# A change to a kernel

A Trainium2 kernel in Tile. Each change is traced through the code before it is run; then its result is given, and at the end why.

## The inputs

From the reference program:

~~~python
kernel_name = 'mk_seq_postln_d1_jaxref_r8_93a8d7'
~~~

The reference program's inputs, by name, type and shape:

~~~text
L0_attn_hidden_states: float32 [2, 512, 512]
L0_attn_Wq: float32 [512, 4096]
L0_attn_bq: float32 [4096]
L0_attn_Wk: float32 [512, 1024]
L0_attn_bk: float32 [1024]
L0_attn_Wv: float32 [512, 1024]
L0_attn_bv: float32 [1024]
L0_attn_Wo: float32 [4096, 512]
L0_attn_bo: float32 [512]
L0_ffn_W_base: float32 [512, 512]
L0_ffn_b_base: float32 [512]
L0_ffn_lora_A: float32 [16, 8, 512]
L0_ffn_lora_B: float32 [16, 512, 8]
L0_ffn_router_W: float32 [16, 512]
L0_ffn_router_b: float32 [16]
L0_ffn_domain_prior: float32 [16]
L0_ffn_active: int32 [4]
~~~

## The kernel

This version passes the check below. Lines that stand in the diff are not repeated here, as marked.

~~~python
from contextlib import ExitStack
import concourse.bass as bass
import concourse.tile as tile
from concourse import mybir
from concourse.bass import ds, ts
from concourse.masks import make_identity
from concourse._compat import with_exitstack
F32 = mybir.dt.float32
I32 = mybir.dt.int32
AF = mybir.ActivationFunctionType
ALU = mybir.AluOpType
AX = mybir.AxisListType
P = 128
H = 32
G = 8
R = H // G
D = 128
HALF = D // 2
THETA = 10000.0
MASKED = -3.0e38
LN_EPS = 1e-5
PRIOR_EPS = 1e-12
SCALING = 2.0
@with_exitstack
def postln_layer_kernel(
    ctx: ExitStack,
    tc: tile.TileContext,
    x: bass.AP,
    Wq: bass.AP,
    bq: bass.AP,
    Wk: bass.AP,
    bk: bass.AP,
    Wv: bass.AP,
    bv: bass.AP,
    Wo: bass.AP,
    bo: bass.AP,
    W_base: bass.AP,
    b_base: bass.AP,
    lora_A: bass.AP,
    lora_B: bass.AP,
    router_W: bass.AP,
    router_b: bass.AP,
    domain_prior: bass.AP,
    active: bass.AP,
    rope: bass.AP,
    out: bass.AP,
):
    nc = tc.nc
    B, S, HID = x.shape
    NT = B * S // P
    TPB = S // P
    KC = HID // P
    E_TOT, RK, _ = lora_A.shape
    O = W_base.shape[0]
    OC = O // P
    EA = active.shape[0]
    EAR = EA * RK
    NU = G * B
    BJ = O // P
    BLK = 32
    QB = P // BLK
    UNIT = S // BLK
    VG = 2
    VN = VG * D
    SCALE = 1.0 / float(D) ** 0.5
    xf = x.flatten_outer_dims()
    outf = out.flatten_outer_dims()
    const = ctx.enter_context(tc.tile_pool(name="const", bufs=1))
    wow = ctx.enter_context(tc.tile_pool(name="wow", bufs=2))
    work = ctx.enter_context(tc.tile_pool(name="work", bufs=2))
    small = ctx.enter_context(tc.tile_pool(name="small", bufs=8))
# ... lines 72 to 84 stand in the diff
    ident = const.tile([P, P], F32, name="ident")
    maskw = const.tile([P, S], F32, name="maskw")
    eps_sb = const.tile([P, 1], F32, name="eps_sb")
    zt = [const.tile([P, QB, TPB - 1 + par, QB, BLK], F32, name=f"zt_{par}") for par in range(2)]
    proj_stack = ExitStack()
    proj = proj_stack.enter_context(tc.tile_pool(name="proj", bufs=1))
    wts = proj_stack.enter_context(tc.tile_pool(name="wts", bufs=2))
    xT = proj.tile([P, KC, B * S], F32, name="xT")
    xs = proj.tile([P, B, 4, KC // 2, S // 2], F32, name="xs")
    setup_stack = ExitStack()
    setup = setup_stack.enter_context(tc.tile_pool(name="setup", bufs=1))
    wqk = {}
    wos = {}
    wvs = {}
    def load_k(g):
# ... lines 100 to 121 stand in the diff
    make_identity(nc, ident)
    nc.gpsimd.memset(maskw, 0.0)
    tri = setup.tile([P, QB, BLK], F32, name="tri")
    nc.gpsimd.memset(tri, 0.0)
    nc.gpsimd.affine_select(
        out=tri, in_=tri, pattern=[[-BLK, QB], [-1, BLK]], compare_op=ALU.is_ge,
        fill=MASKED, base=0, channel_multiplier=1,
    )
    for r in range(QB):
        nc.gpsimd.tensor_copy(maskw[ts(r, BLK), S - BLK :], tri[ts(r, BLK), r, :])
    nc.gpsimd.memset(eps_sb, LN_EPS)
    for z in zt:
        nc.gpsimd.memset(z, 0.0)
    bqk = setup.tile([H + G, D], F32, name="bqk")
    nc.scalar.dma_start(out=bqk[:H, :], in_=bq.rearrange("(h d) -> h d", d=D))
    nc.scalar.dma_start(out=bqk[H:, :], in_=bk.rearrange("(h d) -> h d", d=D))
# ... lines 138 to 154 stand in the diff
    act_p = setup.tile([P, EA], I32, name="act_p")
    act2 = active.rearrange("(a o) -> a o", o=1)
    nc.gpsimd.dma_start(out=act_e, in_=act2)
    for a in range(EA):
        nc.gpsimd.dma_start(out=act_er[ts(a, RK), :], in_=active[a : a + 1].partition_broadcast(RK))
    nc.gpsimd.dma_start(out=act_p, in_=active.partition_broadcast(P))
    lane = setup.tile([P, 1], I32, name="lane")
    nc.gpsimd.iota(lane, pattern=[[0, 1]], base=0, channel_multiplier=1)
    a_act = setup.tile([EAR, HID], F32, name="a_act")
    r_act = setup.tile([EA, HID], F32, name="r_act")
    rb_act = setup.tile([EA, 1], F32, name="rb_act")
    pr_act = setup.tile([EA, 1], F32, name="pr_act")
    b_act = setup.tile([P, EA, BJ * RK], F32, name="b_act")
    def gather_experts():
        def non_negative(idx, n, m, name):
            lift = setup.tile([n, m], I32, name=f"lift_{name}")
            nc.vector.tensor_scalar(lift, idx, 0.0, float(E_TOT), ALU.is_lt, ALU.mult)
            full = setup.tile([n, m], I32, name=f"full_{name}")
            nc.vector.tensor_tensor(full, idx, lift, ALU.add)
            return full
        full_e = non_negative(act_e, EA, 1, "e")
        full_er = non_negative(act_er, EAR, 1, "er")
        full_p = non_negative(act_p, P, EA, "p")
        rank = setup.tile([EAR, 1], I32, name="rank")
        nc.vector.tensor_single_scalar(rank, lane[:EAR, :], RK - 1, op=ALU.bitwise_and)
        idx_a = setup.tile([EAR, 1], I32, name="idx_a")
        row_a = setup.tile([EAR, 1], I32, name="row_a")
        nc.vector.tensor_scalar(row_a, full_er, float(RK), None, ALU.mult)
        nc.vector.tensor_tensor(idx_a, row_a, rank, ALU.add)
        row_b = setup.tile([P, EA], I32, name="row_b")
        nc.vector.tensor_scalar(row_b, full_p, float(P), None, ALU.mult)
        idx_b = setup.tile([P, EA], I32, name="idx_b")
        nc.vector.tensor_tensor(idx_b, row_b, lane.to_broadcast([P, EA]), ALU.add)
        def gather(dst, src, idx):
            nc.gpsimd.indirect_dma_start(
                out=dst, out_offset=None, in_=src,
                in_offset=bass.IndirectOffsetOnAxis(ap=idx, axis=0),
            )
        gather(a_act, lora_A.rearrange("e r n -> (e r) n"), idx_a)
        gather(r_act, router_W, full_e)
        gather(rb_act, router_b.rearrange("(e o) -> e o", o=1), full_e)
        gather(pr_act, domain_prior.rearrange("(e o) -> e o", o=1), full_e)
        for a in range(EA):
            gather(b_act[:, a, :], lora_B.rearrange("e (p j) r -> (e p) (j r)", j=BJ), idx_b[:, a : a + 1])
    def transpose_token_tile(dst, src, pool, tag, copy):
        tp = pool.tile([P, KC, P], F32, tag=tag, name="tp")
        for c in range(KC):
            nc.tensor.transpose(tp[:, c, :], src[:, ts(c, P)], ident)
        copy(dst, tp)
# ... lines 204 to 221 stand in the diff
    pr = {}
    def prior_weights(step):
        if step == 0:
            pr_eps = setup.tile([EA, 1], F32, name="pr_eps")
            nc.vector.tensor_scalar(pr_eps, pr_act, PRIOR_EPS, None, ALU.add)
            pr["lp"] = setup.tile([EA, 1], F32, name="lp")
            nc.scalar.activation(pr["lp"], pr_eps, AF.Ln)
        elif step == 1:
            lpb = setup.tile([EA, 1], F32, name="lpb")
            nc.vector.tensor_tensor(lpb, pr["lp"], rb_act, ALU.add)
            ones = setup.tile([EA, P], F32, name="ones")
            nc.vector.memset(ones, 1.0)
# ... lines 234 to 240 stand in the diff
    qT = {}
    v_sb = {}
    ropes = {}
    psq = {}
    sc = {}
    nmax = {}
    ptile = {}
    rden = {}
    db = {}
    pT = {}
    psc = {}
    ctxT = {}
    pwo = {}
    def unit(u):
        return u // B, u % B
    parts = [(u, i) for u in range(NU) for i in ((2, 3, 0, 1) if u == NU - 1 else range(TPB))]
    def v_mm(gg, t, c, pool, tag):
# ... lines 258 to 267 stand in the diff
        nc.tensor.matmul(
            psq[key], lhsT=wt[:, c, cols], rhs=xT[:, c, ts(b, S)], start=(c == 0), stop=(c == KC - 1))
    def rope_step(key, bias_col, part, dst):
        q = psq[key]
# ... lines 272 to 278 stand in the diff
        elif part == 1:
            nc.vector.scalar_tensor_tensor(
                t2[lo, :], q[hi, :], b_ap[hi, :], rope_sb[hi, 1, :], ALU.add, ALU.mult)
        else:
            nc.vector.scalar_tensor_tensor(
                t2[hi, :], q[lo, :], b_ap[lo, :], rope_sb[lo, 1, :], ALU.add, ALU.mult)
            nc.gpsimd.tensor_tensor(
                dst, t1[:].rearrange("p (n s) -> p n s", s=BLK), t2[:].rearrange("p (n s) -> p n s", s=BLK), ALU.add)
    def k_mm(u, c):
        g, b = unit(u)
        proj_mm(("k", u), ps_k, "k", wqk["k", g], slice(0, D), b, c)
    def k_rope(u, part):
        if part == 0:
            kT[u] = work.tile([P, UNIT, BLK], F32, tag="kT", name=f"kT_{u}")
        rope_step(("k", u), H + unit(u)[0], part, kT[u])
    CH = KC // 2
    TH = S // 2
    ws = {}
    halves = {}
    def x_sums(b):
        bl = [[xT[:, CH * k : CH * (k + 1), b * S + a * TH : b * S + (a + 1) * TH] for a in range(2)] for k in range(2)]
        t1, t2, t3, t4 = (xs[:, b, k] for k in range(4))
        nc.vector.tensor_tensor(t1, bl[0][1], bl[0][0], ALU.subtract)
        nc.vector.tensor_tensor(t2, bl[1][1], t1, ALU.subtract)
# ... lines 303 to 316 stand in the diff
                ps, lhsT=wt[:, c, :], rhs=xt[:, c, :], start=start and c == 0, stop=c == CH - 1,
                skip_group_check=True)
    def q_products(u, k, step):
        g, b = unit(u)
# ... lines 321 to 342 stand in the diff
    def q_sum(u, k, step):
        key = u, k
# ... lines 345 to 351 stand in the diff
            nc.scalar.copy(psq["q", u, 2 * k + 1][:, :TH], z["qx"])
        else:
            nc.vector.tensor_tensor(psq["q", u, 2 * k][:, TH:], z["qy"], z["u2"], ALU.add)
    def q_rope(u, r, part):
        if r == 1 and part == 0:
            qT[u] = work.tile([P, UNIT, R, BLK], F32, tag="qT", name=f"qT_{u}")
        rope_step(("q", u, r), unit(u)[0] * R + r, part, qT[u][:, :, r, :])
    def width(s):
        p, n = divmod(s, QB)
        return p, n, (parts[p][1] * QB + n + 1) * BLK
    def score(s):
        p, n, w = width(s)
        u, i = parts[p]
        sc[s] = ps_sc.tile([P, S], F32, tag="sc", name="sc")
        nc.tensor.matmul(
            sc[s][:, :w], lhsT=qT[u][:, i * QB + n].rearrange("p r s -> p (r s)"),
            rhs=kT[u][:].rearrange("p n s -> p (n s)")[:, :w], start=True, stop=True)
    def masked_max(s):
        w = width(s)[2]
        nmax[s] = small.tile([P, 1], F32, tag="nmax", name="nmax")
        nc.vector.tensor_tensor_reduce(
            sc[s][:, :w], sc[s][:, :w], maskw[:, S - w :], -SCALE, -MASKED, ALU.add, ALU.min, nmax[s])
    def exponentials(s):
        w = width(s)[2]
        ptile[s] = work.tile([P, S], F32, tag="p", name=f"p_{s}", bufs=4)
        rden[s] = small.tile([P, 1], F32, tag="den", name="den")
        nc.scalar.activation(
            ptile[s][:, :w], sc[s][:, :w], AF.Exp, bias=nmax[s], scale=-1.0, accum_out=rden[s])
    def reciprocals(s):
        nc.vector.reciprocal(rden[s], rden[s])
    def normalise(s):
        w = width(s)[2]
        nc.scalar.activation(ptile[s][:, :w], ptile[s][:, :w], AF.Copy, scale=rden[s])
    def blocks_transposed(s):
        p, n, w = width(s)
        i = parts[p][1]
        z, last = zt[i % 2], TPB - 2 + i % 2
        if i:
            nc.vector.transpose(
                z[:, :, last - i : last, n, :].rearrange("p q j s -> p j q s"), ptile[s][:, : i * P])
        nc.vector.transpose(z[:, : n + 1, last, n, :], ptile[s][:, i * P : w])
    def blocks_out(p):
        i = parts[p][1]
        z, last = zt[i % 2], TPB - 2 + i % 2
        db[p] = dram.tile([QB, BLK, R, (i + 1) * P], F32, tag=f"db{i}", name=f"db_{p}")
        for r in range(R):
            nc.sync.dma_start(
                out=db[p][:, :, r, :].rearrange("q t x -> t q x"),
                in_=z[ts(r, BLK), :, last - i : last + 1].rearrange("t q j n s -> t q (j n s)"))
    def blocks_in(p):
        i = parts[p][1]
        pT[p] = work.tile([P, R, (TPB - 1 + i % 2) * P], F32, tag=f"pT{i % 2}", name=f"pT_{p}", bufs=1)
        nc.sync.dma_start(out=pT[p][:, :, : (i + 1) * P], in_=db[p][:].rearrange("q t r x -> (q t) r x"))
    def weigh(p, j):
        u, i = parts[p]
        g, b = unit(u)
        if j == 0:
            psc[p] = ps_ctx.tile([P, R, P], F32, tag="ctx", name="pc")
        nc.tensor.matmul(
# ... lines 411 to 424 stand in the diff
        nc.vector.tensor_tensor(x_sb[:, t, :], pwo[p], x_sb[:, t, :], ALU.add)
    class Norm:
        def __init__(self, pool, n, name):
            self.mv = pool.tile([P, n, 2], F32, name=f"mv_{name}")
            self.rstd = pool.tile([P, n], F32, name=f"rstd_{name}")
            self.pool = pool
        def stats(self, i, src):
            st = self.pool.tile([P, 6], F32, tag="st", name="st", bufs=2)
            nc.vector.bn_stats(st, src)
            nc.vector.bn_aggr(self.mv[:, i, :], st)
        def root(self, lo, hi):
            nc.scalar.activation(self.rstd[:, lo:hi], self.mv[:, lo:hi, 1], AF.Sqrt, bias=eps_sb)
            nc.vector.reciprocal(self.rstd[:, lo:hi], self.rstd[:, lo:hi])
        def apply(self, i, src):
            nc.vector.tensor_scalar(
                src, src, self.mv[:, i, 0:1], self.rstd[:, i : i + 1], ALU.subtract, ALU.mult)
    class Ffn:
        def __init__(self, name, tiles, pool):
            self.name, self.pool, self.n = name, pool, len(tiles)
            self.where = tiles
            self.tiles = [x_sb[:, t, :] for t in tiles]
            self.norm1 = Norm(pool, self.n, f"a{name}")
            self.norm2 = Norm(pool, self.n, f"f{name}")
            self.xT, self.py, self.y = {}, {}, {}
        def own(self, shape, name):
            return self.pool.tile(shape, F32, name=f"{name}_{self.name}")
        def centre(self, i):
            self.norm1.apply(i, self.tiles[i])
        def transpose(self, i, pool, tag):
            self.xT[i] = self.pool.tile([P, KC, P], F32, tag=f"x1T{self.where[i] % TPB}", name=f"x1T_{self.where[i]}")
            transpose_token_tile(self.xT[i], self.tiles[i], pool, tag, nc.scalar.copy)
        def route(self, i):
            if i == 0:
                self.zl = ps_k.tile([P, self.n, EAR + EA], F32, tag="k", name="zl")
            for c in range(KC):
                nc.tensor.matmul(
                    self.zl[:, i, :], lhsT=self.xT[i][:, c, :], rhs=arT[:, c, :],
                    start=(c == 0), stop=(c == KC - 1))
        def logits(self):
            n = self.n
            self.lg = self.own([P, n, EA], "lg")
            lp_all = lp_bc.unsqueeze(1).to_broadcast([P, n, EA])
            nc.vector.tensor_tensor(self.lg, self.zl[:, :, EAR:], lp_all, ALU.add)
            nmx = self.own([P, n], "nmx")
            nc.vector.tensor_reduce(nmx, self.lg, AX.X, ALU.max, negate=True)
            nc.vector.tensor_tensor(
                self.lg, self.lg, nmx.unsqueeze(2).to_broadcast([P, n, EA]), ALU.add)
        def alphas(self):
            n = self.n
            al = self.own([P, n, EA], "al")
            nc.scalar.activation(al, self.lg, AF.Exp)
            sm = self.own([P, n], "sm")
            nc.vector.tensor_reduce(sm, al, AX.X, ALU.add)
            nc.vector.reciprocal(sm, sm)
            nc.vector.tensor_scalar(sm, sm, SCALING, None, ALU.mult)
            nc.vector.tensor_tensor(al, al, sm.unsqueeze(2).to_broadcast([P, n, EA]), ALU.mult)
            self.zs = self.own([P, n, EA, RK], "zs")
            for i in range(n):
                nc.vector.tensor_tensor(
                    self.zs[:, i],
                    self.zl[:, i, :EAR].rearrange("p (a r) -> p a r", r=RK),
                    al[:, i, :].unsqueeze(2).to_broadcast([P, EA, RK]),
                    ALU.mult,
                )
        def low_rank(self):
            self.zT = self.own([EAR + 1, self.n, P], "zT")
            nc.gpsimd.memset(self.zT[EAR:, :, :], 1.0)
            tz = ps_k.tile([EAR, self.n, P], F32, tag="k", name="tz")
            for i in range(self.n):
                nc.tensor.transpose(tz[:, i, :], self.zs[:, i].rearrange("p a r -> p (a r)"), ident)
            nc.vector.tensor_copy(self.zT[:EAR], tz)
        def base(self, i, c, pool, tag):
            if c == 0:
                self.py[i] = pool.tile([P, O], F32, tag=tag, name="py")
            nc.tensor.matmul(
                self.py[i], lhsT=self.xT[i][:, c, :], rhs=wbT[:, c, :], start=(c == 0), stop=False)
        def finish(self, i):
            nc.tensor.matmul(self.py[i], lhsT=self.zT[:, i, :], rhs=bmT, start=False, stop=True)
            t = self.where[i]
            self.y[i] = self.pool.tile([P, O], F32, tag=f"y{t % TPB}", name=f"y_{t}")
            nc.vector.tensor_tensor(self.y[i], self.py[i], self.tiles[i], ALU.add)
            self.norm2.stats(i, self.y[i])
        def store(self, i):
            self.norm2.apply(i, self.y[i])
            nc.sync.dma_start(out=outf[ts(self.where[i], P), :], in_=self.y[i])
    NP = len(parts)
# ... lines 511 to 562 stand in the diff
        gv, tv = divmod(2 * (uk - 3) + (l >= 11), NT)
        gv += 1
        new_v = 0 < gv < G // VG and l in (7, 8, 11, 12) and (gv > 1 or tv >= 3)
# ... lines 566 to 581 stand in the diff
            masked_max(T - 1)
            exponentials(T - 1)
        if 0 <= T - 2 < T_END:
            reciprocals(T - 2)
        if 0 <= T - 4 < T_END:
            blocks_transposed(T - 4)
            if (T - 4) % QB == QB - 1:
                blocks_out((T - 4) // QB)
        if T % QB == 1 and 0 <= T // QB - 2 < NP:
# ... lines 591 to 623 stand in the diff
    setup_stack.close()
    T_PROJ = T_END - 19
    for T in range(T_SETUP, T_PROJ):
        slot(T)
    proj_stack.close()
    ffn_pool = ctx.enter_context(tc.tile_pool(name="ffn", bufs=1))
    wb_sb = ffn_pool.tile([P, OC, HID], F32, name="wb_sb")
    nc.sync.dma_start(out=wb_sb, in_=W_base.rearrange("(c p) n -> p c n", p=P))
    wbT = ffn_pool.tile([P, KC, O], F32, name="wbT")
    order = [i for u, i in parts if u == NU - 1]
    f0 = Ffn("0", list(range(TPB)), ffn_pool)
    fa = Ffn("1a", [TPB + i for i in order[:2]], ffn_pool)
    fb = Ffn("1b", [TPB + i for i in order[2:]], ffn_pool)
    E = T_END
# ... lines 638 to 667 stand in the diff
    for k in range(2):
        fb.centre(k)
    for k in range(2):
        for c in range(KC):
            fa.base(k, c, ps_sc, "sc")
    f0.norm2.root(0, TPB)
# ... lines 674 to 680 stand in the diff
    fb.logits()
    fb.alphas()
    fb.base(0, 0, ps_q, "qx")
    for k in range(2):
        fa.finish(k)
    for c in range(1, KC):
        fb.base(0, c, ps_q, "qx")
    fa.norm2.root(0, 2)
    for k in range(2):
        fa.store(k)
    fb.low_rank()
    fb.base(1, 0, ps_q, "qy")
    fb.finish(0)
    for c in range(1, KC):
        fb.base(1, c, ps_q, "qy")
    fb.norm2.root(0, 1)
    fb.store(0)
    fb.finish(1)
    fb.norm2.root(1, 2)
    fb.store(1)
_INS = [
    'L0_attn_hidden_states', 'L0_attn_Wq', 'L0_attn_bq', 'L0_attn_Wk', 'L0_attn_bk', 'L0_attn_Wv',
    'L0_attn_bv', 'L0_attn_Wo', 'L0_attn_bo', 'L0_ffn_W_base', 'L0_ffn_b_base', 'L0_ffn_lora_A',
    'L0_ffn_lora_B', 'L0_ffn_router_W', 'L0_ffn_router_b', 'L0_ffn_domain_prior', 'L0_ffn_active',
]
_OUTS = [((2, 512, 512), 'float32')]
def _rope_tables(S):
    import numpy as np
    half = np.arange(HALF, dtype=np.float32) / np.float32(HALF)
    inv_freq = np.float32(1.0) / np.float32(THETA) ** half
    ang = (np.arange(S, dtype=np.float32)[None, :] * inv_freq[:, None]).astype(np.float32)
    cos = np.cos(ang.astype(np.float64))
    sin = np.sin(ang.astype(np.float64))
    c = np.concatenate([cos, cos])
    s = np.concatenate([sin, -sin])
    q = 1.0 / np.sqrt(D)
    return np.ascontiguousarray(np.stack([c * q, s * q, c, s], axis=1).astype(np.float32))
def kernel(**inputs):
    import numpy as _np
    import concourse.bacc as _bacc
    import concourse.tile as _tile
    from concourse import mybir as _mybir
    from concourse.bass_utils import run_bass_kernel_spmd as _run
    nc = _bacc.Bacc("TRN2", target_bir_lowering=False, num_devices=1)
    arrays, args = {}, []
    given = [(name, _np.ascontiguousarray(inputs[name])) for name in _INS]
    given.append(("rope_tables", _rope_tables(_OUTS[0][0][1])))
    for name, a in given:
        arrays[f"in_{name}_dram"] = a
        args.append(nc.dram_tensor(f"in_{name}_dram", a.shape, _mybir.dt.from_np(a.dtype), kind="ExternalInput").ap())
    for i, (shape, dtype) in enumerate(_OUTS):
        dt = _mybir.dt.from_np(_np.dtype(dtype))
        args.append(nc.dram_tensor(f"out_{i}_dram", shape, dt, kind="ExternalOutput").ap())
    with _tile.TileContext(nc) as tc:
        postln_layer_kernel(tc, *args)
    r = _run(nc, [arrays], core_ids=[0])
    got = tuple(r.results[0][f"out_{i}_dram"] for i in range(len(_OUTS)))
    return got[0]
~~~

## The check

Each version is built for the chip and then run in the instruction-level simulator with its race detector on. The run must end, and the outputs must be finite and agree with the reference within bounds. A version can fail by a data race, a semaphore race, a deadlock, NaN or inf, wrong values, a read of memory that it has not written, or a refusal by the build. The simulator fills memory that was never written with NaN and refuses most reads of bytes that still belong to an earlier tile. Tile gives a tile its slot at its first write; tiles of one tag take their slots in the order in which the code first writes them, while other ready work may be reordered; a deadlock over slots is found when the kernel is built. The race detector takes semaphore waits and drains, with what follows from them, as order. Queue order serves between TensorE's matmuls and transposes, except in the row-tile case below; on another engine it does not order a compute instruction's write after an earlier compute instruction's read, whatever the distance. It also counts as data races, when nothing orders them, two engines on one PSUM bank and 32-partition quadrant, reads included; two matmuls from different row tiles of one tiling mode into one bank and quadrant; and two Pool instructions in which different Q7 cores both read or both write the same 16 partitions, the cores being counted from each operand's start partition. A wait on an engine's compute instruction covers its earlier compute instructions. Most reads of SBUF or PSUM bytes last written under another tensor's name are refused, padding included.

## Change 1, to the kernel above

~~~diff
--- before.py
+++ after.py
@@ -72,13 +72,12 @@
     ps_q = ctx.enter_context(tc.tile_pool(name="ps_q", bufs=1, space=bass.MemoryType.PSUM))
     ps_k = ctx.enter_context(tc.tile_pool(name="ps_k", bufs=1, space=bass.MemoryType.PSUM))
     ps_sc = ctx.enter_context(tc.tile_pool(name="ps_sc", bufs=2, space=bass.MemoryType.PSUM))
-    ps_ctx = ctx.enter_context(tc.tile_pool(name="ps_ctx", bufs=2, space=bass.MemoryType.PSUM))
+    ps_ctx = ctx.enter_context(tc.tile_pool(name="ps_ctx", bufs=1, space=bass.MemoryType.PSUM))
     ps_wo = ctx.enter_context(tc.tile_pool(name="ps_wo", bufs=1, space=bass.MemoryType.PSUM))
     dram = ctx.enter_context(tc.tile_pool(name="dram", bufs=2, space=bass.MemoryType.DRAM))
     x_sb = const.tile([P, NT, HID], F32, name="x_sb")
     rope_sb = const.tile([P, 2, S], F32, name="rope_sb")
     bqkT = const.tile([P, H + G], F32, name="bqkT")
-    bv_bc = const.tile([P, G * D], F32, name="bv_bc")
     arT = const.tile([P, KC, EAR + EA], F32, name="arT")
     bmT = const.tile([EAR + 1, O], F32, name="bmT")
     lp_bc = const.tile([P, EA], F32, name="lp_bc")
@@ -100,22 +99,21 @@
         wk_g = wts.tile([P, KC, D], F32, tag="wk_g", name=f"wk_{g}")
         nc.sync.dma_start(out=wk_g, in_=Wk[:, ts(g, D)].rearrange("(c p) n -> p c n", p=P))
         wqk["k", g] = wk_g
-    def load_q(g, pieces=1):
-        wq_g = wts.tile([P, KC, R * D], F32, tag="wq_g", name=f"wq_{g}")
-        n = R * D // pieces
-        for k in range(pieces):
-            nc.sync.dma_start(
-                out=wq_g[:, :, ts(k, n)],
-                in_=Wq[:, g * R * D + k * n : g * R * D + (k + 1) * n].rearrange("(c p) n -> p c n", p=P))
-        wqk["q", g] = wq_g
-    def load_wo(g):
-        wo_g = wow.tile([P, R, HID], F32, tag="wo_g", name=f"wo_{g}")
+    def load_q(g, k):
+        wq_g = wts.tile([P, KC, 2 * D], F32, tag="wq_g", name=f"wq_{g}_{k}", bufs=3)
+        lo = (g * R + 2 * k) * D
+        nc.sync.dma_start(out=wq_g, in_=Wq[:, lo : lo + 2 * D].rearrange("(c p) n -> p c n", p=P))
+        wqk["q", g, k] = wq_g
+    def load_wo(g, key=None):
+        wo_g = wow.tile([P, R, HID], F32, tag="wo_g", name=f"wo_{key or g}")
         nc.sync.dma_start(out=wo_g, in_=Wo[ts(g, R * D), :].rearrange("(r p) n -> p r n", p=P))
-        wos[g] = wo_g
+        wos[key or g] = wo_g
     def load_wv(gg):
         wv_g = wts.tile([P, KC, VN], F32, tag="wv_g", name=f"wv_{gg}", bufs=1)
         nc.sync.dma_start(out=wv_g, in_=Wv[:, ts(gg, VN)].rearrange("(c p) n -> p c n", p=P))
-        wvs[gg] = wv_g
+        bv_g = wts.tile([P, VN], F32, tag="bv_g", name=f"bv_{gg}")
+        nc.sync.dma_start(out=bv_g, in_=bv[ts(gg, VN)].partition_broadcast(P))
+        wvs[gg] = wv_g, bv_g
     def load_x(t, n):
         nc.sync.dma_start(
             out=x_sb[:, t : t + n, :], in_=xf[t * P : (t + n) * P, :].rearrange("(t p) n -> p t n", p=P))
@@ -138,17 +136,17 @@
     for t in range(TPB):
         load_x(t, 1)
     load_k(0)
-    load_q(0, 2)
+    load_q(0, 0)
+    load_q(0, 1)
     load_wv(0)
     nc.sync.dma_start(out=rope_sb, in_=rope[:, 2:4, :])
     load_x(TPB, 2)
     load_x(TPB + 2, 2)
-    nc.sync.dma_start(out=bv_bc, in_=bv.partition_broadcast(P))
     bo_bc = setup.tile([P, HID], F32, name="bo_bc")
     nc.sync.dma_start(out=bo_bc, in_=bo.partition_broadcast(P))
     nc.sync.dma_start(out=bmT[EAR : EAR + 1, :], in_=b_base.rearrange("(a n) -> a n", a=1))
     load_wo(0)
-    load_q(1)
+    load_q(1, 0)
     load_k(1)
     act_e = setup.tile([EA, 1], I32, name="act_e")
     act_er = setup.tile([EAR, 1], I32, name="act_er")
@@ -204,18 +202,18 @@
     b_jar = setup.tile([P, BJ, EA, RK], F32, name="b_jar")
     def lora_weights(step):
         if step == 0:
-            ta = ps_wo.tile([P, KC, EAR], F32, tag="wo", name="ta")
+            ta = ps_wo.tile([P, KC, EAR], F32, tag="wx", name="ta")
             for c in range(KC):
                 nc.tensor.transpose(ta[:, c, :], a_act[:, ts(c, P)], ident[:EAR, :EAR])
             nc.vector.tensor_copy(arT[:, :, :EAR], ta)
             nc.vector.tensor_copy(b_jar, b_act.rearrange("p a (j r) -> p j a r", r=RK))
         elif step == 1:
-            tr = ps_wo.tile([P, KC, EA], F32, tag="wo", name="tr")
+            tr = ps_wo.tile([P, KC, EA], F32, tag="wx", name="tr")
             for c in range(KC):
                 nc.tensor.transpose(tr[:, c, :], r_act[:, ts(c, P)], ident[:EA, :EA])
             nc.vector.tensor_copy(arT[:, :, EAR:], tr)
         else:
-            tbm = ps_wo.tile([EAR, BJ, P], F32, tag="wo", name="tbm")
+            tbm = ps_wo.tile([EAR, BJ, P], F32, tag="wx", name="tbm")
             for j in range(BJ):
                 nc.tensor.transpose(tbm[:, j, :], b_jar[:, j, :, :].rearrange("p a r -> p (a r)"), ident)
             nc.vector.tensor_copy(bmT[:EAR, :].rearrange("k (p j) -> k j p", j=BJ), tbm)
@@ -234,7 +232,7 @@
             pr["rep"] = setup.tile([EA, P], F32, name="lp_rep")
             nc.vector.tensor_scalar(pr["rep"], ones, lpb, None, ALU.mult)
         else:
-            pl = ps_wo.tile([P, EA], F32, tag="wo", name="pl")
+            pl = ps_wo.tile([P, EA], F32, tag="wx", name="pl")
             nc.tensor.matmul(pl, lhsT=pr["rep"], rhs=ident[:EA, :EA], start=True, stop=True)
             nc.vector.tensor_copy(lp_bc, pl)
     kT = {}
@@ -258,10 +256,10 @@
         if c == 0:
             psq["v", gg, t] = pool.tile([P, VN], F32, tag=tag, name="pv")
         nc.tensor.matmul(
-            psq["v", gg, t], lhsT=xT[:, c, ts(t, P)], rhs=wvs[gg][:, c, :], start=(c == 0), stop=(c == KC - 1))
+            psq["v", gg, t], lhsT=xT[:, c, ts(t, P)], rhs=wvs[gg][0][:, c, :], start=(c == 0), stop=(c == KC - 1))
     def v_out(gg, t):
         v_sb[gg, t] = work.tile([P, VN], F32, tag="v", name=f"v_{gg}_{t}", bufs=11)
-        nc.vector.tensor_tensor(v_sb[gg, t], psq["v", gg, t], bv_bc[:, ts(gg, VN)], ALU.add)
+        nc.vector.tensor_tensor(v_sb[gg, t], psq["v", gg, t], wvs[gg][1], ALU.add)
     def proj_mm(key, pool, tag, wt, cols, b, c):
         if c == 0:
             psq[key] = pool.tile([P, S], F32, tag=tag, name="pp")
@@ -272,7 +270,7 @@
         lo, hi = slice(0, HALF), slice(HALF, P)
         b_ap = bqkT[:, bias_col : bias_col + 1]
         if part == 0:
-            ropes[key] = wts.tile([P, S], F32, tag="t1", name="t1"), wts.tile([P, S], F32, tag="t2", name="t2")
+            ropes[key] = proj.tile([P, S], F32, tag="t1", name="t1"), proj.tile([P, S], F32, tag="t2", name="t2")
         t1, t2 = ropes[key]
         if part == 0:
             nc.vector.scalar_tensor_tensor(t1, q, b_ap, rope_sb[:, 0, :], ALU.add, ALU.mult)
@@ -303,14 +301,16 @@
         nc.vector.tensor_tensor(t3, bl[1][1], bl[0][1], ALU.subtract)
         nc.vector.tensor_tensor(t4, bl[1][0], t2, ALU.subtract)
     def w_block(g, k, head, c_half):
-        return wqk["q", g][:, CH * c_half : CH * (c_half + 1), ts(2 * k + head, D)]
+        return wqk["q", g, k][:, CH * c_half : CH * (c_half + 1), ts(head, D)]
+    def strassen_sums(engine, a11, a12, a21, a22, s1, s2, s4):
+        engine.tensor_tensor(s1, a21, a22, ALU.add)
+        engine.tensor_tensor(s2, s1, a11, ALU.subtract)
+        engine.tensor_tensor(s4, a12, s2, ALU.subtract)
+        engine.tensor_tensor(a21, a11, a21, ALU.subtract)
     def w_sums(g, k):
-        w = ws[g, k] = proj.tile([P, 4, CH, D], F32, tag=f"ws{k}", name=f"ws_{g}_{k}")
-        a11, a12, a21, a22 = (w_block(g, k, h, c) for h in range(2) for c in range(2))
-        nc.gpsimd.tensor_tensor(w[:, 0], a21, a22, ALU.add)
-        nc.gpsimd.tensor_tensor(w[:, 1], w[:, 0], a11, ALU.subtract)
-        nc.gpsimd.tensor_tensor(w[:, 2], a11, a21, ALU.subtract)
-        nc.gpsimd.tensor_tensor(w[:, 3], a12, w[:, 1], ALU.subtract)
+        w = ws[g, k] = proj.tile([P, 3, CH, D], F32, tag=f"ws{k}", name=f"ws_{g}_{k}")
+        strassen_sums(
+            nc.gpsimd, *(w_block(g, k, h, c) for h in range(2) for c in range(2)), *(w[:, n] for n in range(3)))
     def product(ps, wt, xt, start):
         for c in range(CH):
             nc.tensor.matmul(
@@ -321,22 +321,22 @@
         key = u, k
         w = ws[g, k]
         x1, x2 = (xT[:, CH * c : CH * (c + 1), ts(b, S)] for c in range(2))
-        if step == 0:
-            halves[key] = {n: ps_q.tile([P, TH], F32, tag=n, name=n) for n in ("qx", "qy")}
+        if step == 1:
+            halves[key] = {"qx": ps_q.tile([P, TH], F32, tag="qx", name="qx")}
             product(halves[key]["qx"], w_block(g, k, 0, 0), x1[:, :, :TH], True)
+        elif step == 2:
+            halves[key]["qy"] = ps_q.tile([P, TH], F32, tag="qy", name="qy")
+            product(halves[key]["qy"], w_block(g, k, 0, 1), x2[:, :, :TH], True)
         elif step == 6:
-            halves[key]["qz"] = ps_wo.tile([P, TH], F32, tag="wo", name="qz")
-            product(halves[key]["qz"], w_block(g, k, 0, 1), x2[:, :, :TH], True)
-        elif step == 1:
+            product(halves[key]["qx"], w[:, 1], xs[:, b, 1], False)
+        elif step == 5:
             product(halves[key]["qy"], w[:, 0], xs[:, b, 0], True)
-        elif step == 2:
-            product(halves[key]["qx"], w[:, 1], xs[:, b, 1], False)
-        elif step == 3:
-            product(halves[key]["qx"], w[:, 2], xs[:, b, 2], False)
+        elif step == 7:
+            product(halves[key]["qx"], w_block(g, k, 1, 0), xs[:, b, 2], False)
         elif step == 4:
             product(halves[key]["qx"], w_block(g, k, 1, 1), xs[:, b, 3], False)
         else:
-            product(halves[key]["qy"], w[:, 3], x2[:, :, TH:], False)
+            product(halves[key]["qy"], w[:, 2], x2[:, :, TH:], False)
     def q_copy(u, k, name):
         part = halves[u, k][name] = proj.tile([P, TH], F32, tag=name, name=name)
         nc.scalar.copy(part, halves[u, k]["qx"])
@@ -345,7 +345,7 @@
         z = halves[key]
         if step == 0:
             psq["q", u, 2 * k] = proj.tile([P, S], F32, tag="raw0", name="q0", bufs=2)
-            nc.vector.tensor_tensor(psq["q", u, 2 * k][:, :TH], z["qz"], z["p1"], ALU.add)
+            nc.vector.tensor_tensor(psq["q", u, 2 * k][:, :TH], z["qy"], z["p1"], ALU.add)
         elif step == 2:
             psq["q", u, 2 * k + 1] = proj.tile([P, S], F32, tag="raw1", name="q1")
             nc.vector.tensor_tensor(psq["q", u, 2 * k + 1][:, TH:], z["qy"], z["u3"], ALU.add)
@@ -411,14 +411,62 @@
             psc[p], lhsT=v_sb[g // VG, b * TPB + j][:, ts(g % VG, D)], rhs=pT[p][:, :, ts(j, P)],
             start=(j == 0), stop=(j == i))
     def context_out(p):
-        ctxT[p] = work.tile([P, R, P], F32, tag="ctxT", name=f"ctxT_{p}")
+        ctxT[p] = work.tile([P, R, P], F32, tag="ctxT", name=f"ctxT_{p}", bufs=3)
         nc.scalar.copy(ctxT[p], psc[p])
+    NHALF = HID // 2
+    wt = {}
+    cs = {}
+    pw = {}
+    def wo_block(g, c_half, n_half):
+        return wos[g][:, CH * c_half : CH * (c_half + 1), ts(n_half, NHALF)]
+    def wo_sums(g, step):
+        if step == 0:
+            wt[g] = wow.tile([P, 3, CH, NHALF], F32, tag="wt", name=f"wt_{g}", bufs=1)
+            nc.vector.tensor_tensor(wt[g][:, 0], wo_block(g, 0, 1), wo_block(g, 0, 0), ALU.subtract)
+            nc.vector.tensor_tensor(wt[g][:, 1], wo_block(g, 1, 1), wt[g][:, 0], ALU.subtract)
+        else:
+            nc.vector.tensor_tensor(wo_block(g, 0, 1), wo_block(g, 1, 1), wo_block(g, 0, 1), ALU.subtract)
+            nc.vector.tensor_tensor(wt[g][:, 2], wo_block(g, 1, 0), wt[g][:, 1], ALU.subtract)
+    def ctx_block(k, head, c_half):
+        return ctxT[2 * k + head][:, CH * c_half : CH * (c_half + 1), :]
+    def ctx_sums(k):
+        c = cs[k] = work.tile([P, 3, CH, P], F32, tag="cs", name=f"cs_{k}", bufs=1)
+        strassen_sums(
+            nc.gpsimd, *(ctx_block(k, h, c_half) for h in range(2) for c_half in range(2)), *(c[:, n] for n in range(3)))
+    def wo_products(k, step):
+        g = unit(parts[2 * k][0])[0]
+        if step == 0:
+            pw[k, "x"] = ps_wo.tile([P, NHALF], F32, tag="wx", name="wx")
+            product(pw[k, "x"], ctx_block(k, 0, 0), wo_block(g, 0, 0), True)
+        elif step == 1:
+            pw[k, "y"] = ps_wo.tile([P, NHALF], F32, tag="wy", name="wy")
+            product(pw[k, "y"], ctx_block(k, 0, 1), wo_block(g, 1, 0), True)
+        elif step == 2:
+            product(pw[k, "x"], cs[k][:, 1], wt[g][:, 1], False)
+        elif step == 3:
+            product(pw[k, "y"], cs[k][:, 0], wt[g][:, 0], True)
+        elif step == 4:
+            product(pw[k, "x"], ctx_block(k, 1, 0), wo_block(g, 0, 1), False)
+        elif step == 6:
+            product(pw[k, "x"], ctx_block(k, 1, 1), wt[g][:, 2], False)
+        elif step == 7:
+            product(pw[k, "y"], cs[k][:, 2], wo_block(g, 1, 1), False)
+    def wo_add(k, bank, head, n_half):
+        u, i = parts[2 * k + head]
+        into = x_sb[:, unit(u)[1] * TPB + i, ts(n_half, NHALF)]
+        nc.vector.tensor_tensor(into, pw[k, bank], into, ALU.add)
+    def wo_adds(k, step):
+        for bank, head, n_half in {
+            1: (("x", 0, 0),), 2: (("y", 0, 0),), 3: (("x", 0, 1),), 5: (("x", 1, 1), ("y", 1, 1)),
+            7: (("x", 1, 0),), 8: (("y", 0, 1),),
+        }.get(step, ()):
+            wo_add(k, bank, head, n_half)
     def wo_mm(p, r):
         u, i = parts[p]
         if r == 0:
-            pwo[p] = ps_wo.tile([P, HID], F32, tag="wo", name="po")
+            pwo[p] = ps_wo.tile([P, HID], F32, tag=("wx", "wy")[p % 2], name="po")
         nc.tensor.matmul(
-            pwo[p], lhsT=ctxT[p][:, r, :], rhs=wos[unit(u)[0]][:, r, :], start=(r == 0), stop=(r == R - 1))
+            pwo[p], lhsT=ctxT[p][:, r, :], rhs=wos["last"][:, r, :], start=(r == 0), stop=(r == R - 1))
     def wo_out(p):
         u, i = parts[p]
         t = unit(u)[1] * TPB + i
@@ -511,52 +559,54 @@
     T_END = QB * NP
     T_BEGIN = -24
     LAG_CTX = 12
-    LAG_WO = 16
+    LAG_WO = 20
+    LAST = QB * (NP - TPB)
     extra = {}
     def put(slot, f):
         extra.setdefault(slot, []).append(f)
     copies = (nc.vector.tensor_copy, nc.scalar.copy)
+    spare = ((ps_wo, "wx"), (ps_wo, "wy"), (ps_ctx, "ctx"), (ps_sc, "sc"))
     for t in range(TPB, NT):
         put(T_BEGIN + 3 + t, lambda t=t: transpose_token_tile(
-            xT[:, :, ts(t, P)], x_sb[:, t, :], ps_ctx, "ctx", nc.scalar.copy))
+            xT[:, :, ts(t, P)], x_sb[:, t, :], *spare[t % 4], nc.scalar.copy))
     put(T_BEGIN + 11, lambda: x_sums(1))
     def v_tile(gg, t, pool, tag):
         for c in range(KC):
             v_mm(gg, t, c, pool, tag)
         v_out(gg, t)
-    for t in range(TPB):
-        put(T_BEGIN + 1 + 2 * t, lambda t=t: v_tile(0, t, ps_wo, "wo"))
-        put(T_BEGIN + 11 + 2 * t, lambda t=t: v_tile(0, TPB + t, ps_wo, "wo"))
-        if t < 3:
-            put(1 + 4 * t, lambda t=t: v_tile(1, t, ps_wo, "wo"))
-    put(-5, lambda: load_wv(1))
-    put(-4, gather_experts)
+    put(T_BEGIN + 4, gather_experts)
+    for n, (gg, t) in enumerate([(0, t) for t in range(NT)] + [(1, t) for t in range(3)]):
+        put(2 * n - 3, lambda n=n, gg=gg, t=t: v_tile(gg, t, *spare[n % 2]))
     for k in range(3):
-        put(5 + 2 * k, lambda k=k: prior_weights(k))
-        put(11 + 2 * k, lambda k=k: lora_weights(k))
+        put(-9 + 2 * k, lambda k=k: prior_weights(k))
+        put(12 + 2 * k, lambda k=k: lora_weights(k))
+    put(-7, lambda: load_q(1, 1))
+    put(12, lambda: load_wv(1))
+    put(9, lambda: load_wo(1))
     for t in range(NT):
         put(2 + t, lambda t=t: nc.gpsimd.tensor_tensor(x_sb[:, t, :], x_sb[:, t, :], bo_bc, ALU.add))
     for g in range(1, G):
         for k in range(R // 2):
             put(2 * UNIT * (g - 1) + 8 * k, lambda g=g, k=k: w_sums(g, k))
     for g in range(2, G):
-        put(2 * UNIT * (g - 2) + 7, lambda g=g: (load_q(g), load_k(g)))
-    put(6, lambda: load_wo(1))
-    for g in range(2, G):
-        put(2 * UNIT * (g - 2) + 49, lambda g=g: load_wo(g))
+        put(2 * UNIT * (g - 1) - 24, lambda g=g: (load_q(g, 0), load_k(g)))
+        put(2 * UNIT * (g - 1) - 1, lambda g=g: load_q(g, 1))
+        put(2 * UNIT * (g - 2) + 53, lambda g=g: load_wo(g))
+    put(2 * UNIT * (G - 2) + 53, lambda: load_wo(G - 1, "last"))
     for gg in range(2, G // VG):
         put(4 * UNIT * (gg - 1) + 30, lambda gg=gg: load_wv(gg))
+    for g in range(G):
+        for k in range(2):
+            put(2 * UNIT * g + LAG_WO - 1 + k, lambda g=g, k=k: wo_sums(g, k))
     def slot(T):
-        pc, j = divmod(T - LAG_CTX, QB)
-        if not 0 <= pc < NP or j > parts[pc][1]:
-            pc = None
-        if pc is not None:
-            weigh(pc, j)
         uq, step = divmod(T + 24, UNIT)
         kq, step = divmod(step, 8)
         now = 0 <= uq < NU
         if now and step in (0, 1, 2, 4, 5, 6):
-            q_products(uq, kq, (0, 1, 2, None, 3, 4, 5)[step])
+            q_products(uq, kq, {0: 2, 1: 6, 2: 5, 4: 7, 5: 4, 6: 3}[step])
+        un, kn = (uq, 1) if kq == 0 else (uq + 1, 0)
+        if 0 <= un < NU and step == 7:
+            q_products(un, kn, 1)
         uk, l = divmod(T + UNIT, UNIT)
         if 0 < uk < NU and l < KC:
             k_mm(uk, l)
@@ -566,16 +616,22 @@
         if new_v:
             for c in range(2):
                 v_mm(gv, tv, 2 * (l in (8, 12)) + c, ps_k, "k")
-        pw, r = divmod(T - LAG_WO, QB)
-        if not 0 <= pw < NP or r < 2:
-            pw = None
-        if pw is not None:
-            wo_mm(pw, 2 * (r - 2))
-            wo_mm(pw, 2 * (r - 2) + 1)
+        kw, sw = divmod(T - LAG_WO, 8)
+        products = 0 <= kw < LAST // 8
+        if products:
+            wo_products(kw, sw)
+        pl, r = divmod(T - 18, QB)
+        plain = NP - TPB <= pl < NP and r >= 2
+        if plain:
+            wo_mm(pl, 2 * (r - 2))
+            wo_mm(pl, 2 * (r - 2) + 1)
         if 0 <= T < T_END:
             score(T)
-        if now and step == 0:
-            q_products(uq, kq, 6)
+        pc, j = divmod(T - LAG_CTX, QB)
+        if not 0 <= pc < NP or j > parts[pc][1]:
+            pc = None
+        if pc is not None:
+            weigh(pc, j)
         if 0 <= T - 3 < T_END:
             normalise(T - 3)
         if 0 <= T - 1 < T_END:
@@ -591,33 +647,44 @@
             blocks_in(T // QB - 2)
         if pc is not None and j == parts[pc][1]:
             context_out(pc)
-        if now and step in (0, 2, 4):
-            q_copy(uq, kq, ("p1", "u2", "u3")[step // 2])
+        if 0 <= (T - LAG_WO + 1) // 8 < LAST // 8 and (T - LAG_WO + 1) % 8 == 0:
+            ctx_sums((T - LAG_WO + 1) // 8)
+        if 0 <= un < NU and step == 7:
+            q_copy(un, kn, "p1")
+        if now and step in (2, 4):
+            q_copy(uq, kq, ("u2", "u3")[step // 2 - 1])
         if now and step in (1, 5, 7):
             q_sum(uq, kq, step // 2)
         ur, sr = divmod(T + 24 - 6, UNIT)
         kr, sr = divmod(sr, 8)
         if 0 <= ur < NU and sr < 6:
             q_rope(ur, 2 * kr + (sr < 3), sr % 3)
-        if 0 <= uk < NU and KC <= l < KC + 3:
-            k_rope(uk, l - KC)
+        if 0 <= uk < NU and l in (KC, KC + 1):
+            for c in ((0,), (1, 2))[l - KC]:
+                k_rope(uk, c)
         if new_v and l in (8, 12):
             v_out(gv, tv)
-        if pw is not None and r == QB - 1:
-            wo_out(pw)
+        if products:
+            wo_adds(kw, sw)
+        if sw == 0 and 0 < kw <= LAST // 8:
+            wo_adds(kw - 1, 8)
+        if plain and r == QB - 1:
+            wo_out(pl)
         for f in extra.pop(T, ()):
             f()
     ctx.enter_context(tc.manual_schedule())
     for t in range(TPB):
-        transpose_token_tile(xT[:, :, ts(t, P)], x_sb[:, t, :], ps_ctx, "ctx", copies[t % 2])
+        transpose_token_tile(xT[:, :, ts(t, P)], x_sb[:, t, :], *spare[t], copies[t % 2])
     x_sums(0)
-    tb = ps_wo.tile([P, H + G], F32, tag="wo", name="tb")
+    tb = ps_wo.tile([P, H + G], F32, tag="wx", name="tb")
     nc.tensor.transpose(tb, bqk, ident[: H + G, : H + G])
     nc.vector.tensor_copy(bqkT, tb)
     for k in range(R // 2):
         w_sums(0, k)
     for c in range(KC):
         k_mm(0, c)
+    q_products(0, 0, 1)
+    q_copy(0, 0, "p1")
     T_SETUP = 20
     for T in range(T_BEGIN, T_SETUP):
         slot(T)
@@ -638,30 +705,30 @@
     for c in range(OC):
         put(T_PROJ + 2 + c, lambda c=c: transpose_token_tile(wbT[:, :, ts(c, P)], wb_sb[:, c, :], ps_k, "k", nc.scalar.copy))
     for k in range(TPB):
-        put(E - 13 + QB * k, lambda k=k: f0.norm1.stats(k, f0.tiles[k]))
-    put(E + 1, lambda: f0.norm1.root(0, TPB))
+        put(E + (-3, -2, 4, 4)[k], lambda k=k: f0.norm1.stats(k, f0.tiles[k]))
+    put(E + 5, lambda: f0.norm1.root(0, TPB))
     for k in range(TPB):
-        put(E + 1 + k // 2, lambda k=k: f0.centre(k))
-        put(E + 3 + k // 2, lambda k=k: f0.transpose(k, ps_q, ("qx", "qy")[k % 2]))
-        put(E + 5, lambda k=k: f0.route(k))
-    put(E + 5, f0.logits)
-    put(E + 6, f0.alphas)
+        put(E + 5 + k // 2, lambda k=k: f0.centre(k))
+        put(E + 7 + k // 2, lambda k=k: f0.transpose(k, ps_q, ("qx", "qy")[k % 2]))
+        put(E + 9, lambda k=k: f0.route(k))
+    put(E + 9, f0.logits)
+    put(E + 10, f0.alphas)
     banks = ((ps_sc, "sc"), (ps_sc, "sc"), (ps_q, "qx"), (ps_q, "qy"))
     for k in range(TPB):
         for c in range(KC):
-            put(E + 6 + 2 * k + c // 2, lambda k=k, c=c: f0.base(k, c, *banks[k]))
-    put(E + 9, f0.low_rank)
+            put(E + 10 + 2 * k + c // 2, lambda k=k, c=c: f0.base(k, c, *banks[k]))
+    put(E + 13, f0.low_rank)
     for k in range(TPB):
-        put(E + 10 + k // 2 + 2 * (k == TPB - 1), lambda k=k: f0.finish(k))
+        put(E + 14 + k // 2 + 2 * (k == TPB - 1), lambda k=k: f0.finish(k))
     for k in range(2):
-        put(E + 3 + QB * k, lambda k=k: fa.norm1.stats(k, fa.tiles[k]))
-        put(E + 11 + QB * k, lambda k=k: fb.norm1.stats(k, fb.tiles[k]))
-        put(E + 10, lambda k=k: fa.centre(k))
-        put(E + 12, lambda k=k: fa.transpose(k, ps_ctx, "ctx"))
-        put(E + 13, lambda k=k: fa.route(k))
-    put(E + 9, lambda: fa.norm1.root(0, 2))
-    put(E + 14, fa.logits)
-    for T in range(T_PROJ, E + QB + LAG_WO - 4):
+        put(E + 5 + QB * k, lambda k=k: fa.norm1.stats(k, fa.tiles[k]))
+        put(E + 13 + QB * k, lambda k=k: fb.norm1.stats(k, fb.tiles[k]))
+        put(E + 11, lambda k=k: fa.centre(k))
+        put(E + 13, lambda k=k: fa.transpose(k, ps_ctx, "ctx"))
+        put(E + 14, lambda k=k: fa.route(k))
+    put(E + 10, lambda: fa.norm1.root(0, 2))
+    put(E + 15, fa.logits)
+    for T in range(T_PROJ, E + 18):
         slot(T)
     fb.norm1.root(0, 2)
     fa.alphas()
@@ -674,7 +741,7 @@
     for k in range(TPB):
         f0.store(k)
     for k in range(2):
-        fb.transpose(k, ps_ctx, "ctx")
+        fb.transpose(k, ps_wo, ("wx", "wy")[k])
     fa.low_rank()
     for k in range(2):
         fb.route(k)
~~~

### Trace

1. Hunks in order.
   - Pools: `ps_ctx` goes to `bufs=1` and `bv_bc` goes away.
   - Loads: `load_q(g, k)` has half tiles with `bufs=3`; `load_wo` gets `key`; `load_wv` also loads `bv_g`.
   - Start: two `load_q(0, k)`, then `load_q(1, 0)`.
   - LoRA and prior PSUM tiles move to tag "wx".
   - `v_mm`/`v_out` use the pair in `wvs`; `t1`/`t2` move to `proj`.
   - Q path: `strassen_sums` works in place on a21, `ws` has 3 parts, the products are re-stepped and "qz" goes.
   - Output projection: `wo_sums`, `ctx_sums`, `wo_products`, `wo_adds`; `ctxT` gets `bufs=3`.
   - Slot timing: `LAG_WO = 20`, `LAST`, new `put` times, `slot` rewritten.
   - Tail: `f0` steps move by +4, except its stats; `fa` transpose and route move by +1; `fb` transposes use "wx"/"wy".

2. Constants. B=2, S=512, HID=512 give TPB=4, NT=8, KC=4, UNIT=16, NU=16, NP=64, T_END=E=256, LAST=240, CH=2, TH=256.

3. PSUM. Tags are qx, qy, k, two sc, one ctx, wx, wy: eight banks. The Trainium skill's PSUM page gives eight, so this fits. `psc[p]` begins in slot 12+4p and the previous one is copied out by 12+4(p-1)+3 = 11+4p, so one ctx bank holds.

4. SBUF. Growth is `wt` 6 KiB, `cs` 3, `ctxT` 2, `bv_g` 2: 13 KiB per partition. Savings are `bv_bc` 4, `wq_g` 4, `ws` 2, `t1`/`t2` 4: 14 KiB. During the projection phase it shrinks. In the tail, `proj` with its 32 KiB of `xT` and `xs` is already closed. No space fault is found.

5. Q weights. Is a slot reused too early? The fourth tile, `load_q(1, 1)` at slot -7, takes the slot of (0,0), read last by u=1, k=0 in slot -2. The sync queue waits; the readers do not need sync, so it resumes. `w_sums(1,1)` comes at slot 8, after the load. `ws[1,0]` is made at slot 0, before `q_products(2,0,1)` at slot 7. Closed.

6. Q products. `qx` takes P1 a slot early (step 7 of the previous block); the previous `qx` is read last at step 5. `qy` holds P2 at step 0 and is read at step 1 by `nc.vector.tensor_tensor(psq["q", u, 2 * k][:, :TH], z["qy"], z["p1"], ALU.add)`, then restarted with P5 at step 2. S3 lies in a21, read by `w_block(g, k, 1, 0)`. Consistent.

7. Output algebra. S1=A21+A22, S2=S1-A11, S4=A12-S2, a21=A11-A21; wt0=B12-B11, wt1=B22-wt0, B12 becomes B22-B12, wt2=B21-wt1. Bank x runs P1, +P6, +P7, +A22·wt2; bank y runs P2, then P5, +P3. The adds give C11=P1+P2, C12=(P1+P6)+(P5+P3), C22=U3+P5, C21=U3+A22·wt2. This is Winograd's form and correct. Each x or y value is read before the next product in program order; P1, P2 and P5 begin with `start` true, and the others accumulate on set bits as the PSUM page states.

8. Lifetimes there.
   - `ctxT[2k+1]` is written by slot 19+8k, before `ctx_sums(k)` in that slot.
   - `ctxT[2k+2]` takes the slot of `ctxT[2k-1]`, read last at 18+8k; its write is at 20+8k or later.
   - `cs[k+1]` is written at the end of slot 27+8k, after step 7 reads `cs[k]`.
   - `wt_1` is written at 51; `wt_0` is read last at 50.
   - `load_wo(2)` at 53 follows the last read of `wo_0` at 51; "last" at 245 follows the last read of `wo_6` at 243.

   All close.

9. V and setup. The `v_tile` runs at slots -3 to 17 end before `wx` is first used for products at 20. `load_wv(1)` at 12 follows the eighth v tile at 11 and precedes its use at 13. Setup closes after slot 19; the last LoRA step is at 16. Closed.

10. Tail of the output projection. Plain matmuls for p=60 to 63 run at 260/261, 264/265, 268/269, 272/273. The last x add is at 259, the last y add at 260. Tile 2 of `f0` is complete at 260, and its stats are at E+4=260 after `wo_adds`. `fa` stats at 261 and 265 follow `wo_out`. Closed.

11. FFN tiles: do the `x1T` slots still turn over? The tag is `f"x1T{self.where[i] % TPB}"` in `ffn_pool`, which has `bufs=1`. `f0` has where 0 to 3, so tags x1T0 to x1T3. `order` is 2,3,0,1, so `fa` has where 6, 7: tags x1T2 and x1T3. So `fa.xT[0]` needs the slot of `f0.xT[2]`.

12. Readers of `f0.xT[2]`: `put(E + 10 + 2 * k + c // 2, lambda k=k, c=c: f0.base(k, c, *banks[k]))`. With k=2 that is slot 270 for c=0,1 and 271 for c=2,3; with k=3 it is 272 and 273. `fa.transpose` is at E+13=269: TensorE transposes into ctx, then `nc.scalar.copy` is the first write of the new x1T2 tile. That copy must wait for `f0.base(2, 3)` in slot 271.

13. `put(E + 14, lambda k=k: fa.route(k))` is slot 270. Its extras run in put order: `f0.base(2, 0)`, `f0.base(2, 1)`, `f0.finish(0)`, `f0.finish(1)`, `fa.route(0)`, `fa.route(1)`. `fa.route(0)` is a TensorE matmul with `lhsT=self.xT[i][:, c, :]`, reading what the ScalarE copy has yet to write.

14. The cycle: `fa.route(0)` waits for the ScalarE copy; the copy waits for `f0.base(2, 2)` and `f0.base(2, 3)`; these stand behind `fa.route(0)` in TensorE order. The TensorE page says matmuls start and complete in program order, so none passes the other. A second instance: `fa.transpose(1)` waits for `f0.base(3, 3)` in 273, while `fa.route(1)` is in 270. With ctx at one buffer, `fa.transpose(1)` also waits for the first copy to drain ctx, so TensorE may already stop in slot 269.

15. Was the earlier timing free of this? `base(2)` was at E+10/11, `base(3)` at E+12/13, `fa.transpose` at E+12, `fa.route` at E+13. In E+13, `f0.base(3, 2)` and `(3, 3)` were put before `fa.route`, and ctx had two buffers, so TensorE reached the last readers first. Moving `f0` by four and `fa` by one undid that.

16. Could reordering save it? The code enters `tc.manual_schedule()` before the slots, which points to code order; its definition is not printed. If ready matmuls could be hoisted, `f0.base(2, 2)` might pass ahead, and with it the cycle would go. For transpose two behind ctx the same holds.

17. Weighing. Algebra, space, PSUM banks and the other lifetimes close. The x1T2/x1T3 turnover is a circular wait in code order on TensorE and ScalarE, certain whenever that order is kept, and is found at build. The forecast is a deadlock.

Verdict before the run: it deadlocks (chance of passing: 10 in 100).

### Result

The version deadlocked.

~~~text
DeadlockException: Deadlock detected!
Tile tp_6788 (needed by I-6789, InstMatmult from kernel.py::200) is waiting for a slot of tag 'ctx' of pool 'ps_ctx' (bufs=1); all of that tag's slots are held by tp_6781.
Tile x1T_6_6780 (needed by I-6786, InstTensorCopy from kernel.py::201) is waiting for a slot of tag 'x1T2' of pool 'ffn' (bufs=1); all of that tag's slots are held by x1T_2_6692.
If the tiles on a line above must be live at the same time, raise bufs= for their tag or give some of them another tag.
  line 801, in kernel: with _tile.TileContext(nc) as tc:
~~~

## Trying a fix

Step 14 found it: `tp_6788` is `fa.transpose(1)` waiting for the one ctx slot, held by `tp_6781`; its copy I-6786 needs `x1T2`, held by `x1T_2_6692` until `f0.base(2, 3)`, queued behind I-6789. Each `fa` transpose and route must follow its tile's last `f0.base`.

~~~diff
--- before.py
+++ after.py
@@ -725,8 +725,8 @@
         put(E + 13 + QB * k, lambda k=k: fb.norm1.stats(k, fb.tiles[k]))
         put(E + 11, lambda k=k: fa.centre(k))
-        put(E + 13, lambda k=k: fa.transpose(k, ps_ctx, "ctx"))
-        put(E + 14, lambda k=k: fa.route(k))
+        put(E + 15 + 2 * k, lambda k=k: fa.transpose(k, ps_ctx, "ctx"))
+        put(E + 15 + 2 * k, lambda k=k: fa.route(k))
     put(E + 10, lambda: fa.norm1.root(0, 2))
-    put(E + 15, fa.logits)
+    put(E + 17, fa.logits)
     for T in range(T_PROJ, E + 18):
         slot(T)
~~~

Slots 271 and 273 hold `f0.base(2, 3)` and `f0.base(3, 3)`, put before the `fa` steps, so each copy's slot can free without a later matmul; the first copy then frees ctx. Slot 273 is the loop's last, so nothing is dropped, and `fa.logits` still follows both routes. The "k" bank is free after `f0.low_rank` in 269. No memory is added. A race or wrong values hidden by the build stop remain the risk. Chance of passing: 83 in 100.

The patched version passed the check.

The run confirms that the patched order passes the whole check, deadlock included; it was not run on a chip. The patch cures the cycle and gives up early placement: the `fa` transposes move from 269 to 271 and 273. "Each `fa` transpose and route must follow" is too strong: `fa.transpose(0)` alone may stand ahead of `f0.base(2, 3)`; the matmuls that wait for its copy may not.

## Why change 1 failed

The deciding rule, from the check's text, is that a tile gets its slot at its first write, here the ScalarE copy; that copy must also free the one ctx slot for `fa.transpose(1)`, and queue order on TensorE then closes the cycle. Before the change `f0.base(2, c)` stood at E+10 and E+11, ahead of `fa.transpose` at E+12. With two ctx slots TensorE could pass both transposes and reach `f0.base(3, 2)` and `f0.base(3, 3)`, put ahead of `fa.route` in E+13.

On a chip. The build stops while the instructions are being ordered, so no program exists and nothing reaches a chip.

The trace in hindsight. The trace's forecast was right. Steps 11 and 12 decided it: the shared tag, and the last readers placed after the transposes. Step 14 led with `fa.route(0)` as the blocked matmul; its closing clause, a stop already in slot 269 through the single ctx buffer, is what the message reports. With two ctx buffers the `fa.route(0)` cycle would likely remain (not run). Step 5 is one slot off by the code: the last read of the `wq_g` tile (0,0) is `w_block(g, k, 1, 1)` at step 5 of the block, slot -3, since slot -2 reads only `w[:, 2]` of the weights; its conclusion stands. Step 16 left open whether a matmul could be hoisted; the result settles that doubt, since none broke the cycle. The x1T3 instance in step 14 is closed in the patched version too, where `f0.base(3, 3)` stands ahead of `fa.transpose(1)` within slot 273.

To carry over. When a change shifts two phases that share a single-buffer tag by different amounts, list the last readers of the old tile and check that they stand, in code order, before the first instruction on the same engine that must wait, directly or through another tile's slot, for the new tile's write. Count also the PSUM buffers that let the engine run on past that write.
